# A change to a kernel

A Trainium2 kernel in Tile. Each change is traced through the code before it is run; then its result is given, and at the end why.

## The kernel

This version passes the check below. Parts that the changes do not touch are left out, as marked.

~~~python
import heapq
import random
from contextlib import ExitStack
import concourse.bass as bass
import concourse.tile as tile
from concourse import mybir
from concourse.masks import make_identity, make_upper_triangular
from concourse._compat import with_exitstack
F32 = mybir.dt.float32
AF = mybir.ActivationFunctionType
ALU = mybir.AluOpType
AX = mybir.AxisListType
WS = 7
DISP = 3
NEG = -1e30
HEADS, HD = 4, 32
U_ORDER = (7, 0, 1, 2, 3, 4, 5, 6)
KB = 7
WARM = 12
TOL2 = 2.0 ** -38
KEYS = ('f', 'a', 'k')
class Buf:
    def __init__(self, tag):
        self.tag = tag
        self.place = None
class Step:
    def __init__(self, engine, cost, rank, emit, after, takes, drops, lag):
        self.engine, self.cost, self.rank, self.emit = engine, cost, rank, emit
        self.takes, self.drops, self.lag = takes, drops, lag
        self.tiles = False
        self.then = []
        self.missing = 0
        for a in after:
            if a is not None:
                a.then.append(self)
                self.missing += 1
class Plan:
    HOP = 0.06
    MARGIN = 0.12
    PASSES = 200
    AHEAD = (30.0, 20.0, 10.0, 5.0)
    SWITCH = 0.1
    NEAR = 3.0
    def __init__(self, bufs):
        self.bufs = dict(bufs)
        self.steps = []
    def step(self, engine, cost, rank, emit, after=(), takes=(), drops=(), lag=None):
        if isinstance(cost, tuple):
            cost, lag = cost
        lag = cost if lag is None else lag
        if engine not in ("PE", "SP"):
            lag += self.MARGIN
        s = Step(engine, cost, rank, emit, after, takes, drops, lag)
        s.n = len(self.steps)
        self.steps.append(s)
        return s
    def run(self, missing, then, rank, gate, begin=None, done=None):
        events, ready, busy, tiles = [], {}, {}, {}
        start = [None] * len(self.steps)
        n = 0
        def push(t, kind, s):
            nonlocal n
            n += 1
            heapq.heappush(events, (t, n, kind, s))
# ... lines 65 to 125 left out
        def begin(s):
            takes = [d for d in s.takes if d not in where]
            tags = [d.tag for d in takes]
            if any(len(left[tag]) < tags.count(tag) for tag in tags):
                return False
            for d in takes:
                where[d], before = left[d.tag].pop(0)
                if before is not None:
                    behind.setdefault(s.n, []).extend(users[before])
            return True
        def done(s):
            for d in s.drops:
                count[d] -= 1
                if not count[d]:
                    left[d.tag].append((where[d], d))
# ... lines 141 to 148 left out
        if any(t is None for t in start):
# ... lines 150 to 164 left out
    def emit(self):
# ... lines 166 to 181 left out
        start, self.span, where, _ = best
        for d, place in where.items():
            d.place = place
        for s in sorted(self.steps, key=lambda s: start[s.n]):
            s.emit()
# ... lines 187 to 206 left out
):
    nc = tc.nc
    B, H, W, C = x.shape
    P = 128
    T = H * W
    NCH = P // 4
    CH = T // NCH
    CK = P
    G = 4
    GT = G * CK
    GROUPS = [(t0, [CK] * G) for t0 in range(0, T - GT + 1, GT)]
    GROUPS.append((T // GT * GT, [T % GT]))
    assert T % GT == CK // 2
    NG = len(GROUPS)
    assert (H + DISP) ** 2 + GT <= 8 * 512 and H % NG == 0 and T % NCH == 0 and CH % KB == 0
    SIDE = H + DISP
    NW = W // WS
    WT = WS * WS
    UT = NW * WT
    NU = H // WS
    const = ctx.enter_context(tc.tile_pool(name="const", bufs=1))
    dram = ctx.enter_context(
        tc.tile_pool(name="dram", bufs=1, space=bass.MemoryType.DRAM)
    )
    NJ = CH // KB
    NQ = B // 4
    NS = 8
    x3_d = dram.tile([B * T, C], F32, name="x3_d")
    xs_d = dram.tile([NJ, P, B - 1, KB, NCH], F32, name="xs_d")
    xn_d = {
        key: dram.tile([B - 1, NG - 1, 4, P, P], F32, name=f"xn{key}_d") for key in KEYS
    }
    hold = ctx.enter_context(tc.tile_pool(name="hold", bufs=1))
    xt_bufs = [hold.tile([P, G * NG, C], F32, name=f"xt_buf{i}") for i in range(3)]
    xw_bufs = [hold.tile([P, NU, 512], F32, name=f"xw_buf{i}") for i in range(2)]
    oT_buf0 = hold.tile([P, NU, 512], F32, name="oT_buf0")
    spare = [hold.tile([P, G * NG, C], F32, name=f"spare{i}") for i in range(2)]
    staged = hold.tile([P, CH, NCH], F32, name="staged")
    def group_tokens(g):
        return GROUPS[g][0], GROUPS[g][0] + sum(GROUPS[g][1])
    def chunks_of(g, xt):
        return xt[: GROUPS[g][1][0], G * g : G * g + len(GROUPS[g][1]), :]
    def whole_chunks(g, xt):
        return xt[:, G * g : G * g + len(GROUPS[g][1]), :]
    def tokens_of(g, image):
        t0, t1 = group_tokens(g)
        return image[t0:t1].rearrange("(k p) c -> p k c", p=GROUPS[g][1][0])
    def load_group(b, xt, g, engine):
        engine.dma_start(
            chunks_of(g, xt), tokens_of(g, x[b].rearrange("h w c -> (h w) c"))
        )
    TB = T // 32
    def block_part(to, q):
        return flat(to)[32 * q : 32 * (q + 1), 0:T].rearrange("p (t c) -> p t c", c=32)
    def load_blocks(b, to, q):
        nc.sync.dma_start(
            block_part(to, q),
            x[b]
            .rearrange("h w c -> (h w) c")
            .rearrange("(t p) c -> p t c", p=32)[:, :, 32 * q : 32 * (q + 1)],
        )
    def load_xs(to, m, first, last):
        nc.sync.dma_start(
            to.rearrange("p n c -> p (n c)").rearrange("p (b f) -> p b f", b=B)[
                :, first:last
            ],
            xs_d[m, :, first:last].rearrange("p b k n -> p b (k n)"),
        )
    def last_xs(to, m):
        part = to.rearrange("p n c -> p (n c)").rearrange(
            "p (b k n) -> p b k n", b=B, k=KB
        )[:, B - 1]
        nc.gpsimd.tensor_copy(part, staged[:, KB * m : KB * (m + 1), :])
    def flat(to):
        dims = " ".join("abc"[: len(to.shape) - 1])
        return to.rearrange(f"p {dims} -> p ({dims})")
    def load_x3(to, m, first, last):
        src = x3_d.rearrange("(g q j) c -> q g (j c)", q=P, j=CH)
        nc.sync.dma_start(
            flat(to)[:, 0 : NQ * KB * C].rearrange("p (g f) -> p g f", g=NQ)[
                :, first:last
            ],
            src[:, first:last, KB * C * m : KB * C * (m + 1)],
        )
    s0 = ExitStack()
    front = s0.enter_context(tc.tile_pool(name="front", bufs=1))
    ident = const.tile([P, P], F32, name="ident")
    make_identity(nc, ident)
    mhalf = const.tile([P, 1], F32, name="mhalf")
    nc.gpsimd.memset(mhalf, -0.5)
    mean_sb = front.tile([P, P], F32, name="mean_sb")
    nc.gpsimd.memset(mean_sb, 1.0 / C)
    pb_sb = front.tile([P, WT], F32, name="pb_sb")
# ... lines 300 to 302 left out
    def constant(name, shape, src, queue=nc.sync, pool=front):
        to = pool.tile(shape, F32, name=name)
        queue.dma_start(to, src)
        return to
    gavg_sb = constant("gavg_sb", [P, P], group_avg)
    wqkv_sb = constant("wqkv_sb", [P, 3 * P], w_qkv)
    wmask_sb = constant("wmask_sb", [P, 2, NW, WT], win_mask)
    nc.sync.dma_start(pb_sb[0:WT, :], pos_bias)
    nc.sync.dma_start(pb_sb[64 : 64 + WT, :], pos_bias)
    wout_sb = constant("wout_sb", [P, P], w_out)
    bout_sb = constant("bout_sb", [P, C], b_out.partition_broadcast(P))
    raw = front.tile([P, GT], F32, name="raw")
# ... lines 315 to 319 left out
    causal_sb = front.tile([P, P], F32, name="causal_sb")
# ... lines 321 to 324 left out
    bqk_neg = front.tile([P, 2], F32, name="bqk_neg")
    bqk_one = front.tile([P, 2], F32, name="bqk_one")
    awc_sb = front.tile([P, 3 * P], F32, name="awc_sb")
    fwTc_sb = front.tile([P, P], F32, name="fwTc_sb")
    bst = const.tile([P, B * NS, 6], F32, name="bst")
    def stir(to, n):
        for _ in range(n):
            nc.tensor.matmul(to, ident, ident, start=True, stop=True)
    with ExitStack() as s1:
        keep = s1.enter_context(tc.tile_pool(name="keep", bufs=1))
        work = s1.enter_context(tc.tile_pool(name="work", bufs=2))
        small = s1.enter_context(tc.tile_pool(name="small", bufs=4))
        def bank(buf, p, *dims):
            n = 1
            for m in dims:
                n *= m
            v = banks[buf.place][:p, 0:n]
            return v.rearrange("p (a b) -> p a b", a=dims[0]) if len(dims) > 1 else v
        owned = {}
        def own(buf, *shape):
            key = buf.tag, buf.place
            if key == ("A", 0):
                return raw.rearrange("p (k c) -> p k c", k=G)
            if key not in owned:
                owned[key] = keep.tile(list(shape), F32, name=f"{buf.tag}_{buf.place}")
            return owned[key]
        AT_SPARE = {"xm": 0, "xp": 3}
        def at_spare(buf):
            k = AT_SPARE[buf.tag] + buf.place
            if k >= NG:
                return flat(xw_bufs[k - NG])[:, NU * 512 - GT :]
            return flat(spare[1])[:, GT * k : GT * (k + 1)]
        NQ2 = 64 + WT
        psum = bass.MemoryType.PSUM
        ps = s1.enter_context(tc.tile_pool(name="ps", bufs=1, space=psum))
        BK = 512
        pairs = [ps.tile([P, 2, BK], F32, name=f"pair{i}") for i in range(2)]
        banks = [ps.tile([P, BK], F32, name=f"bank{i}") for i in range(3)]
        state_bank = ps.tile([P, C + 1], F32, name="state_bank")
        for pair in pairs:
            nc.vector.memset(pair, 0.0)
        p_bufs = []
        for i in range(2):
            pb = keep.tile([P, 2, NW, 64], F32, name=f"p_buf{i}")
            nc.gpsimd.memset(pb[..., WT:], 0.0)
            p_bufs.append(pb)
        x_bufs = []
        for i in range(2):
            if i:
                xb = flat(oT_buf0)[:, NU * 512 - 64 * NW :]
                xb = xb.rearrange("p (w k) -> p w k", w=NW)
            else:
                xb = keep.tile([P, NW, 64], F32, name=f"x_buf{i}")
            nc.gpsimd.memset(xb[..., WT:], 0.0)
            x_bufs.append(xb)
        q_bufs = []
        for i in range(2):
            qb = keep.tile([P, UT], F32, name=f"q_buf{i}")
            q_bufs.append(qb)
        v_bufs = []
        for i in range(2):
            vb = keep.tile([P, G, C + 1], F32, name=f"v_buf{i}")
# ... lines 387 to 391 left out
        plan = Plan(
            {
# ... lines 394 to 404 left out
                "s": 2,
                "pT": 1,
                "xn": 1,
                "xnT": 1,
# ... lines 409 to 417 left out
        SLOT = 13.0
        LEAD = 2.6
        made = {}
        def with_bias():
            wm = wmask_sb.rearrange("p a w k -> p (a w) k")
            nc.vector.tensor_tensor(
                wm, wm, pb_sb.unsqueeze(1).to_broadcast([P, 2 * NW, WT]), ALU.add
            )
        def biases_qk():
            nc.vector.tensor_scalar(bqk_neg, bqk_sb, -1.0, None, ALU.mult)
            nc.vector.tensor_scalar(bqk_one, bqk_sb, 1.0, None, ALU.add)
        def centre(w, to, n, after):
            o, bc = {}, Buf("b")
            def means():
                o["pc"] = bank(bc, P, n)
                nc.tensor.matmul(o["pc"], mean_sb, w, start=True, stop=True)
            def less():
                nc.vector.tensor_tensor(to, w, o["pc"], ALU.subtract)
                nc.vector.tensor_scalar(to, to, float(C) ** 0.5, None, ALU.mult)
            s = plan.step("PE", 0.7, -1.0, means, [after], takes=[bc])
            return plan.step("DVE", 1.2, -1.0, less, [s], drops=[bc, weights])
        weights = Buf("A")
        s = issued = plan.step("SP", 0.1, -1.0, lambda: None, takes=[weights], lag=19.0)
        made["mask"] = plan.step("DVE", 1.6, -1.0, with_bias, [s])
        made["bqk"] = plan.step("DVE", 0.3, 0.5, biases_qk, [s])
        made["awc"] = centre(awT_sb, awc_sb, 3 * P, s)
        made["fwTc"] = centre(fwT_sb, fwTc_sb, P, s)
        def load(b, rank, paced):
            t = {"xt": xt_bufs[b % 3]}
            bufs = [Buf(f"xt{NG * (b % 3) + g}") for g in range(NG)]
            if b == 0:
                first = plan.step("SP", 0.1, rank, lambda: None, takes=bufs)
                parts = []
                for g in range(NG):
                    parts.append(
                        plan.step(
                            "SP", 0.1, rank, lambda: None, [first], lag=4.8 + 0.8 * g
                        )
                    )
                loads[b] = parts
                return t, bufs, parts
            parts = []
            for g in range(NG):
                after = [issued] if b < 3 else [loads[b - 3][g]]
                if b == 2:
                    def touch(g=g):
                        nc.gpsimd.memset(t["xt"][0:1, G * g, 0:1], 0.0)
# ... lines 465 to 469 left out
                def emit(g=g):
                    load_group(b, t["xt"], g, nc.sync)
                parts.append(
                    plan.step(
                        "SP",
# ... lines 475 to 477 left out
                        after,
                        takes=[bufs[g]],
                        lag=6.0 if b < 3 else 5.0,
                    )
                )
            loads[b] = parts
            return t, bufs, parts
        loads = {}
        def load_turned(b, rank):
            buf = Buf("spare")
            parts = []
            for q in range(4):
                parts.append(
                    plan.step(
                        "SP",
                        2.4,
                        rank + q,
                        lambda q=q: load_blocks(b, spare[0], q),
                        [issued, *parts[-1:]],
                        takes=[buf],
                        lag=12.0 if b < 3 else 7.0,
                    )
                )
            return buf, parts
        def transpose_group(pt, xg):
            for cc in range(xg.shape[1]):
                nc.tensor.transpose(
                    pt[:, CK * cc : CK * (cc + 1)], xg[:, cc, :], ident
                )
        def part(g, full, mini):
            return full if g < NG - 1 else mini
        def held_by(steps, t0, t1):
            return steps[t0 // GT : (t1 - 1) // GT + 1]
        def image_rows(xw_buf):
            return flat(xw_bufs[xw_buf.place])[:, 0 : SIDE * SIDE].rearrange(
                "p (y c) -> p y c", y=SIDE
            )
        def turned(b, t, loaded, xw_buf, rank):
# ... lines 516 to 519 left out
            R = H // NG
# ... lines 521 to 524 left out
                def turn_rows(j=j):
                    n = R * W
                    nc.vector.transpose(
                        image_rows(xw_buf)[:, R * j : R * (j + 1), 0:W],
                        flat(spare[0])[:, n * j : n * (j + 1)],
                    )
# ... lines 531 to 542 left out
            for g in range(0 if b else NG):
                bt = Buf("b")
                rk = rank + SLOT * 6.0 * g / NG
                def turn(g=g, bt=bt):
                    t0, t1 = group_tokens(g)
                    xg = whole_chunks(g, t["xt"])
                    pt = bank(bt, P, CK * xg.shape[1])
                    o[g] = pt[:, 0 : t1 - t0]
                    transpose_group(pt, xg)
                def copy(g=g):
                    xw = image_rows(xw_buf)
                    t0, t1 = group_tokens(g)
                    at = t0
                    while at < t1:
                        y, c = divmod(at, W)
                        m = 0 if c else (t1 - at) // W
                        n = m * W if m else min(W - c, t1 - at)
                        src = o[g][:, at - t0 : at - t0 + n]
                        if m:
                            src = src.rearrange("p (y c) -> p y c", y=m)
                            nc.scalar.copy(xw[:, y : y + m, 0:W], src)
                        else:
                            nc.scalar.copy(xw[:, y, c : c + n], src)
                        at += n
                pe = plan.step(
                    "PE",
                    part(g, (0.44, 0.60), (0.11, 0.28)),
                    rk,
                    turn,
                    [loaded[g]],
                    takes=[bt, xw_buf],
                )
                cp = plan.step(
                    "ACT",
                    part(g, (0.58, 0.71), (0.15, 0.28)),
                    rk,
                    copy,
                    [pe],
                    drops=[bt],
# ... lines 582 to 584 left out
            for j in range(NG):
                def stat(j=j):
                    if o["st"] is None:
                        o["st"] = small.tile(
                            [P, NG, 6], F32, tag="gst", name=f"gst_{b}", bufs=2
                        )
                    rows = image_rows(xw_buf)[:, R * j : R * (j + 1), 0:W]
                    nc.vector.bn_stats(o["st"][:, j, :], rows)
# ... lines 593 to 604 left out
            def again():
                xw = image_rows(xw_buf)
                nc.gpsimd.tensor_copy(xw[:, 0:H, W:SIDE], xw[:, 0:H, 0:DISP])
                nc.gpsimd.tensor_copy(xw[:, H:SIDE, :], xw[:, 0:DISP, :])
            def mean():
                o["mv"] = small.tile([P, 2], F32, tag="mv", name=f"mv_{b}", bufs=2)
                nc.vector.bn_aggr(o["mv"], o["st"].rearrange("p g s -> p (g s)"))
            def group_mean():
                if b == 0:
                    stir(state_bank[:, 0:P], 6)
                o["pg"] = bank(bg, P, 1)
                nc.tensor.matmul(o["pg"], gavg_sb, o["mv"][:, 0:1], start=True, stop=True)
            def spread():
                o["gm"] = small.tile([P, 1], F32, tag="gm", name=f"gm_{b}", bufs=2)
                nc.vector.tensor_scalar(o["gm"], o["pg"], -1.0, None, ALU.mult)
                d = small.tile([P, 1], F32, tag="gd", name=f"gd_{b}", bufs=2)
                nc.vector.tensor_scalar(d, o["pg"], o["mv"][:, 0:1], None, ALU.subtract)
                o["q"] = small.tile([P, 1], F32, tag="gq", name=f"gq_{b}", bufs=2)
                nc.vector.tensor_scalar(
                    o["q"], d, d, o["mv"][:, 1:2], ALU.mult, ALU.add
                )
            def group_var():
                if b == 0:
                    stir(state_bank[:, 0:P], 3)
                o["pv"] = bank(bv, P, 1)
                nc.tensor.matmul(o["pv"], gavg_sb, o["q"], start=True, stop=True)
            def eps():
                o["ve"] = small.tile([P, 1], F32, tag="gve", name=f"gve_{b}", bufs=2)
                nc.vector.tensor_scalar(o["ve"], o["pv"], 1e-5, None, ALU.add)
            def root():
                o["rs"] = small.tile([P, 1], F32, tag="grs", name=f"grs_{b}", bufs=2)
                nc.gpsimd.tensor_tensor(o["rs"], o["ve"], mhalf, ALU.pow)
            def shift():
                if b == 0:
                    stir(state_bank[:, 0:P], 6)
                o["nb"] = small.tile([P, 1], F32, tag="gnb", name=f"gnb_{b}", bufs=2)
                nc.gpsimd.tensor_tensor(o["nb"], o["gm"], o["rs"], ALU.mult)
            s = plan.step("DVE", (0.26, 0.35), rk, mean, stats)
            s = plan.step("PE", (0.15, 0.29), rk, group_mean, [s], takes=[bg])
            s = plan.step("DVE", (0.49, 0.57), rk, spread, [s], drops=[bg])
            s = plan.step("PE", (0.16, 0.32), rk, group_var, [s], takes=[bv])
            s = plan.step("DVE", (0.06, 0.15), rk, eps, [s], drops=[bv])
            s = plan.step("POOL", (0.52, 0.55), rk, root, [s])
# ... lines 648 to 650 left out
        def row_parts(u):
            y0 = WS * u + DISP
            if y0 + WS <= H:
                return ((0, y0, WS),)
            return ((0, y0, H - y0), (H - y0, 0, WS - (H - y0)))
        last_turn = [None, None]
        last_score = [None, None]
        last_value = [None, None]
        def window_row(b, u, i, o, t, taken, normed, xw_buf, oT_buf, rank):
            n = f"{b}_{u}"
            d = {}
            bq, bk, bv = Buf("b"), Buf("b"), Buf("b")
            kT, v, s, pT = Buf("kT"), Buf("v"), Buf("s"), Buf("pT")
            asc, apt, apa = Buf("a"), Buf("a"), Buf("a")
            qT = q_bufs[i % 2]
            pr = p_bufs[i % 2]
            nb = 2 * NW
            def gather_windows():
                y = DISP + WS * u
                d["xk"] = x_bufs[i % 2]
                nc.scalar.activation(
                    d["xk"][:, :, 0:WT].rearrange("p w (i j) -> p w i j", i=WS),
                    image_rows(xw_buf)[:, y : y + WS, DISP:SIDE].rearrange(
                        "p i (w j) -> p w i j", w=NW
                    ),
                    AF.Identity,
                    bias=o["nb"],
                    scale=o["rs"],
                )
            def proj(j, key, buf):
                xk = d["xk"][:, :, 0:WT]
                d[key] = bank(buf, P, NW, WT)
                nc.tensor.matmul(
                    d[key], wqkv_sb[:, j * P : (j + 1) * P], xk, start=True, stop=True
                )
            def q_out():
                nc.scalar.activation(
                    qT,
                    d["pq"].rearrange("p w k -> p (w k)"),
                    AF.Copy,
                    scale=HD**-0.5,
                )
            def k_out():
                d["kT"] = own(kT, P, UT)
                nc.scalar.copy(d["kT"], d["pk"].rearrange("p w k -> p (w k)"))
            def values():
                d["pv"] = bank(bv, P, NW // 2, P)
                for w2 in range(NW // 2):
                    nc.tensor.matmul(
                        d["pv"][:, w2, :],
                        d["xk"][:, 2 * w2 : 2 * w2 + 2, :].rearrange(
                            "p w k -> p (w k)"
                        ),
                        wqkv_sb[:, 2 * P : 3 * P],
                        start=True,
                        stop=True,
                    )
            def v_out():
                d["v"] = own(v, P, NW // 2, P)
                nc.scalar.copy(d["v"], d["pv"])
            def scores():
                sc = pairs[asc.place]
                d["sc"] = sc
                for w in range(NW):
                    for hh in range(2):
                        for hp in range(2):
                            r = HD * (2 * hp + hh)
                            nc.tensor.matmul(
                                sc[64 * hh : 64 * hh + WT, hp, w * WT : (w + 1) * WT],
                                qT[r : r + HD, w * WT : (w + 1) * WT],
                                d["kT"][r : r + HD, w * WT : (w + 1) * WT],
                                start=True,
                                stop=True,
                            )
            def masked():
                d["s"] = own(s, P, 2, NW, WT)
                mask = wmask_sb[:, 1 if u == NU - 1 else 0]
                nc.vector.tensor_tensor(
                    d["s"].rearrange("p h w k -> p h (w k)"),
                    d["sc"][:, :, 0:UT],
                    mask.rearrange("p w k -> p (w k)")
                    .unsqueeze(1)
                    .to_broadcast([P, 2, UT]),
                    ALU.add,
                )
                d["sf"] = d["s"].rearrange("p h w k -> p (h w) k")
            def maxima():
                d["mx"] = small.tile([P, nb], F32, tag="mx", name=f"mx_{n}")
                nc.vector.tensor_reduce(d["mx"], d["sf"], AX.X, ALU.max)
            def minus():
                nc.gpsimd.tensor_tensor(
                    d["sf"],
                    d["sf"],
                    d["mx"].unsqueeze(2).to_broadcast([P, nb, WT]),
                    ALU.subtract,
                )
            prf = pr.rearrange("p h w k -> p (h w) k")[:, :, 0:WT]
            def expo():
                nc.scalar.activation(prf, d["sf"], AF.Exp)
            def sums():
                d["sm"] = small.tile([P, nb], F32, tag="sm", name=f"sm_{n}")
                nc.vector.tensor_reduce(d["sm"], prf, AX.X, ALU.add)
                d["rc"] = small.tile([P, nb], F32, tag="rc", name=f"rc_{n}")
                nc.vector.reciprocal(d["rc"], d["sm"])
            def scaled():
                nc.gpsimd.tensor_tensor(
                    prf, prf, d["rc"].unsqueeze(2).to_broadcast([P, nb, WT]), ALU.mult
                )
            def turn():
                pt = pairs[apt.place].rearrange("p h (w q) -> p h w q", w=NW // 2)
                d["pt"] = pt
                for hp in range(2):
                    for w2 in range(NW // 2):
                        nc.tensor.transpose(
                            pt[:, hp, w2, 0:NQ2],
                            pr[0:NQ2, hp, 2 * w2 : 2 * w2 + 2, :].rearrange(
                                "p w k -> p (w k)"
                            ),
                            ident[0:NQ2, 0:NQ2],
                        )
            def turn_out():
                d["pT"] = own(pT, P, 2, NW // 2, P)
                nc.scalar.copy(d["pT"][..., 0:NQ2], d["pt"][..., 0:NQ2])
            def mix():
                pa = pairs[apa.place]
                d["pa"] = pa
                for w2 in range(NW // 2):
                    for h in range(HEADS):
                        for par in range(2):
                            a = 64 * par
                            nc.tensor.matmul(
                                pa[HD * h : HD * (h + 1), par, w2 * WT : (w2 + 1) * WT],
                                d["v"][a : a + WT, w2, HD * h : HD * (h + 1)],
                                d["pT"][
                                    a : a + WT, h // 2, w2, 64 * (h % 2) : 64 * (h % 2) + WT
                                ],
                                start=True,
                                stop=True,
                            )
            def mix_out():
                if "oT" not in t:
                    t["oT"] = flat(oT_buf0)
                rows = t["oT"][:, DISP : DISP + T].rearrange(
                    "p (y w q j) -> p q w y j", y=H, w=NW // 2, q=2
                )
                first = t["oT"][:, 0:T].rearrange("p (y c) -> p y c", y=H)
                last = NW // 2 - 1
                for par in range(2):
                    src = d["pa"][:, par, 0 : UT // 2].rearrange(
                        "p (w i j) -> p w i j", w=NW // 2, i=WS
                    )
                    for i0, y0, m in row_parts(u):
                        at, ys = slice(i0, i0 + m), slice(y0, y0 + m)
                        pieces = [(rows[:, 0, :, ys], src[:, :, at])]
# ... lines 805 to 811 left out
                        for to, piece in pieces:
                            nc.scalar.copy(to, piece)
            st = plan.step
            xk = st("ACT", (0.48, 0.59), rank, gather_windows, [*taken, *normed, last_value[i % 2]], drops=[xw_buf])
            pq = st("PE", (0.67, 0.83), rank, lambda: proj(0, "pq", bq), [xk, last_score[i % 2]], takes=[bq])
            q = st("ACT", (0.48, 0.59), rank, q_out, [pq], drops=[bq])
            pk = st("PE", (0.67, 0.83), rank, lambda: proj(1, "pk", bk), [pq], takes=[bk])
            k = st("ACT", (0.48, 0.59), rank, k_out, [pk], takes=[kT], drops=[bk])
            pv = st("PE", (0.89, 1.06), rank, values, [pk], takes=[bv])
            last_value[i % 2] = pv
            vo = st("ACT", (0.48, 0.59), rank, v_out, [pv], takes=[v], drops=[bv])
            sc = st("PE", (0.88, 0.95), rank, scores, [q, k, last_turn[i % 2]], takes=[asc], drops=[kT])
            last_score[i % 2] = sc
            m = st("DVE", (0.88, 0.97), rank, masked, [sc, None if b else made["mask"]], takes=[s], drops=[asc])
            m = st("DVE", (0.87, 0.96), rank, maxima, [m])
            m = st("POOL", (1.47, 1.51), rank, minus, [m])
            e = st("ACT", (0.77, 0.88), rank, expo, [m], drops=[s])
            m = st("DVE", (1.17, 1.26), rank, sums, [e])
            m = st("POOL", (1.48, 1.52), rank, scaled, [m])
            tu = st("PE", (0.77, 0.94), rank, turn, [m], takes=[apt])
            last_turn[i % 2] = tu
            tu = st("ACT", (0.81, 0.92), rank, turn_out, [tu], takes=[pT], drops=[apt])
            mi = st("PE", (0.74, 0.81), rank, mix, [tu, vo], takes=[apa], drops=[pT, v])
            sc.tiles = mi.tiles = True
            cost = (0.91, 1.04) if u < NU - 1 else (1.47, 1.65)
            return st("ACT", cost, rank, mix_out, [mi], takes=[oT_buf], drops=[apa])
        last_pd = [[], []]
        chain = {"state": None, "kept": None, "buf": None, "project": None, "a": None, "f": None, "k": None}
        def blocks_moved(key, b, g):
            return key in KEYS and b < B - 1 and g < NG - 1
        def through_dram(key, b, g, src, xp, rank, after, drops):
            there = xn_d[key][b, g]
            runs = there.rearrange("s (q i) r -> i (s q) r", q=4)
            def away():
                nc.sync.dma_start(
                    there.rearrange("s p r -> p s r"),
                    src().rearrange("p (s r) -> p s r", s=4),
                )
            def back():
                for s4 in range(4):
                    to = at_spare(xp)[32 * s4 : 32 * (s4 + 1)]
                    if key == "k":
                        to = to.rearrange("i (n c) -> i n c", c=32)
                        part = runs[:, :, 32 * s4 : 32 * (s4 + 1)]
                    else:
                        to = to.rearrange("i (q r) -> i q r", q=4)
                        part = there[s4].rearrange("(q i) r -> i q r", q=4)
                    nc.sync.dma_start(to, part)
            s = plan.step("SP", 0.7, rank, away, after, drops=drops, lag=5.5)
            return plan.step("SP", 1.6, rank, back, [s], takes=[xp], lag=5.5 + (0.5 if key == "k" else 0.0))
        def layer_scale(t, g, d, key, rank, after, to, drops=()):
# ... lines 863 to 867 left out
            def stats():
                st6 = small.tile([P, G, 6], F32, tag="lst", name=f"lst_{n}")
                d["st"] = st6[:np, :nk]
                for cc in range(nk):
                    nc.vector.bn_stats(d["st"][:, cc, :], xg[:, cc, :])
            def join():
                s6 = d["st"].rearrange("p c s -> p s c")
                dm = small.tile([P, G], F32, tag="ld", name=f"ld_{n}")[:np, :nk]
                v = small.tile([P, G], F32, tag="lv", name=f"lv_{n}")[:np, :nk]
# ... lines 877 to 881 left out
                rs = small.tile([P, G], F32, tag="lrs", name=f"lrs_{n}")
# ... lines 883 to 886 left out
            def scale():
                if blocks:
# ... lines 889 to 895 left out
                    return
                d["xn"] = own(xn, P, G, C)[:, :nk]
                (nc.vector if end else nc.gpsimd).tensor_tensor(
                    d["xn"][:np],
# ... lines 900 to 902 left out
                )
            def turn():
                if end:
                    stir(state_bank[:, 0:P], 7 if nk > 1 else 3)
                pt = bank(bt, P, nk * CK)
                d["pt"] = pt[:, 0 : nk * np]
                transpose_group(pt, d["xn"])
            def out():
                d["xT"] = own(to, P, GT)
                nc.scalar.copy(d["xT"][:, : nk * np], d["pt"])
            def turn_blocks():
                d["xT"] = own(to, P, GT)
                nc.vector.transpose(
                    d["xT"].rearrange("p (k s i) -> p k s i", k=G, s=4),
                    at_spare(xp).rearrange("p (q k c) -> p k q c", q=4, k=G),
                )
# ... lines 919 to 921 left out
            cost = part(g, (1.01, 1.05), (0.36, 0.40))
            sc = plan.step(
                "DVE" if end else "POOL",
                part(g, (0.68, 0.77), (0.20, 0.28)) if end else cost,
# ... lines 926 to 931 left out
            if blocks:
                s = through_dram(key, t["b"], g, lambda: d["xm"], xp, rank, [sc], [xn])
                s = plan.step(
                    "DVE",
# ... lines 936 to 942 left out
                chain[key] = s
                return s, sc
            s = plan.step(
                "PE",
                part(g, (0.44, 0.60), (0.11, 0.28)),
                rank,
                turn,
                [sc],
                takes=[bt],
                drops=[xn],
# ... lines 953 to 962 left out
            chain[key] = s
            return s, sc
        def store(b, g, t, done, xt_buf, rank):
            def emit():
                nc.sync.dma_start(
                    tokens_of(g, x3_d[T * b : T * (b + 1)]), chunks_of(g, t["xt"])
                )
# ... lines 970 to 980 left out
        def token_group(b, g, i, t, turned_x, rows_done, oT_buf, xt_buf, rank):
# ... lines 982 to 989 left out
            def plus_bias():
                nc.gpsimd.tensor_tensor(
                    xg,
                    xg,
                    bout_sb[:np].unsqueeze(1).to_broadcast([np, nk, C]),
                    ALU.add,
                )
            def project():
                po = bank(bo, P, nk, C)
                d["po"] = po[:np]
                for cc in range(nk):
                    nc.tensor.matmul(
                        po[:, cc, :],
                        t["oT"][:, t0 + CK * cc : t0 + CK * (cc + 1)],
                        wout_sb,
                        start=True,
                        stop=True,
                    )
            def plus_attention():
                nc.vector.tensor_tensor(xg, d["po"], xg, ALU.add)
            bo = Buf("b")
            s0 = st("POOL", part(g, (1.23, 1.27), (0.40, 0.45)), rank - SLOT, plus_bias, [turned_x, None if b else issued])
            s1 = st(
                "PE",
                part(g, (0.89, 1.05), (0.22, 0.38)),
                rank,
# ... lines 1016 to 1024 left out
            def feature(j):
                key = f"f{j}"
                bp, r, f = Buf("b"), Buf("r"), Buf(key)
                def proj():
                    d[f"p{j}"] = bank(bp, P, nt)
                    nc.tensor.matmul(
                        d[f"p{j}"],
                        awc_sb[:, j * P : (j + 1) * P],
                        d["xT"][:, :nt],
                        start=True,
                        stop=True,
                    )
                def relu():
                    d[f"r{j}"] = own(r, P, GT)[:, :nt]
                    nc.scalar.activation(
                        d[f"r{j}"],
                        d[f"p{j}"],
                        AF.Relu,
                        bias=bqk_neg[:, j : j + 1],
                        scale=-1.0,
                    )
                def expo():
                    nc.scalar.activation(d[f"r{j}"], d[f"r{j}"], AF.Exp, scale=-1.0)
                def larger():
                    d[key] = own(f, P, GT)
                    nc.vector.scalar_tensor_tensor(
                        d[key][:, :nt],
                        d[f"p{j}"],
                        bqk_one[:, j : j + 1],
                        d[f"r{j}"],
                        ALU.add,
                        ALU.max,
                    )
                p = st("PE", part(g, (0.86, 1.02), (0.17, 0.33)), rank, proj, [xo, *first], takes=[bp], drops=[xnT])
                s = st("ACT", part(g, (0.58, 0.69), (0.22, 0.31)), rank, relu, [p], takes=[r])
                s = st("ACT", part(g, (0.53, 0.63), (0.16, 0.26)), rank, expo, [s])
# ... lines 1061 to 1064 left out
            def chunk(f, cc):
                return f[:, CK * cc : CK * (cc + 1)]
            def values():
                pv = bank(bv, P, nk, C)
                d["pv"] = pv[:np]
                for cc in range(nk):
                    nc.tensor.matmul(
                        pv[:, cc, :],
                        chunk(d["xT"], cc),
                        awc_sb[:, 2 * P : 3 * P],
                        start=True,
                        stop=True,
                    )
            def v_out():
                nc.vector.tensor_tensor(
                    v1[:np, :nk, 0:C],
                    d["pv"],
                    bv_sb[:np].unsqueeze(1).to_broadcast([np, nk, C]),
                    ALU.add,
                )
# ... lines 1085 to 1087 left out
            def turn_k():
                d["pk"] = bank(bk, P, nk, C)
                for cc in range(nk):
                    nc.tensor.transpose(d["pk"][:, cc, :], chunk(d["f1"], cc), ident)
            def k_out():
                d["k"] = own(k, P, G, C)
                nc.scalar.copy(d["k"], d["pk"])
            def turn_blocks():
                d["k"] = own(k, P, G, C)
                nc.vector.transpose(d["k"].rearrange("p k c -> p (k c)"), at_spare(xp))
# ... lines 1098 to 1114 left out
            def products():
                d["pA"] = bank(bA, P, nk, np)
                for cc in range(nk):
                    nc.tensor.matmul(
                        d["pA"][:, cc, :],
                        chunk(d["f1"], cc),
                        chunk(d["f0"], cc)[:, :np],
                        start=True,
                        stop=True,
                    )
            def A_out():
                d["A"] = own(A, P, G, CK)[:, :nk]
                nc.vector.tensor_tensor(
                    d["A"][:, :, :np],
                    d["pA"],
                    causal_sb[:, :np].unsqueeze(1).to_broadcast([P, nk, np]),
                    ALU.mult,
                )
# ... lines 1133 to 1135 left out
            def attend(cc):
                c = G * g + cc
                if cc == 0:
                    d["pn"] = pairs[apn.place]
                to = d["pn"][:, cc // 2, (C + 1) * (cc % 2) : (C + 1) * (cc % 2 + 1)]
                if c > 0:
                    nc.tensor.matmul(
                        to, chunk(d["f0"], cc), t["states"][c], start=True, stop=False
                    )
                nc.tensor.matmul(
                    to, d["A"][:, cc, :], v1[:, cc, :], start=c == 0, stop=True
                )
            def gather(cc):
                c = G * g + cc
                if c == 0:
                    t["pd"] = state_bank
                nc.tensor.matmul(
                    t["pd"],
                    d["k"][:, cc, :],
                    v1[:, cc, :],
                    start=c == 0,
                    stop=True,
                    skip_group_check=True,
                )
            def copy_state(cc, buf):
                c = G * g + cc
                state = own(buf, P, C + 1)
                nc.scalar.copy(state, t["pd"])
                t.setdefault("states", {})[c + 1] = state
# ... lines 1165 to 1201 left out
            def divisors():
                na, ni = max(nk // 2, 1), min(nk, 2)
                pn4 = d["pn"][:np, 0:na, 0 : ni * (C + 1)].rearrange(
                    "p a (i c) -> p a i c", i=ni
                )
                d["pn4"] = pn4
                den = small.tile([P, 2, 2], F32, tag="den", name=f"den_{n}")
                den = den[:np, 0:na, 0:ni]
                nc.vector.tensor_scalar(den, pn4[:, :, :, C], 1e-6, None, ALU.add)
                rd = small.tile([P, 2, 2], F32, tag="rd", name=f"rd_{n}")
                d["rd"] = rd[:np, 0:na, 0:ni]
                nc.vector.reciprocal(d["rd"], den)
            def update():
                for cc in range(nk):
                    nc.vector.scalar_tensor_tensor(
                        xg[:, cc, :],
                        d["pn4"][:, cc // 2, cc % 2, 0:C],
                        d["rd"][:, cc // 2, cc % 2 : cc % 2 + 1],
                        xg[:, cc, :],
                        ALU.mult,
                        ALU.add,
                    )
# ... lines 1224 to 1229 left out
            def whole():
                d["pw"] = bank(bw, P, nt)
                nc.tensor.matmul(d["pw"], fwTc_sb, df["xT"][:, :nt], start=True, stop=True)
# ... lines 1233 to 1259 left out
        def store_inputs(b, t, done, rank):
            def emit():
                nc.sync.dma_start(
                    xs_d[:, :, b].rearrange("m p k n -> p m (k n)"),
                    t["xsT"].rearrange("p (m k) n -> p m (k n)", k=KB),
                )
            return plan.step(
                "SP", 4.0, rank, emit, done, drops=[t["xs_buf"]], lag=8.0
            )
        bss = []
        most = (B - 1) / B
        bma = const.tile([P, 2], F32, name="bma")
        def most_stats():
            n = (B - 1) * NS
            nc.vector.bn_aggr(bma, bst[:, 0:n].rearrange("p g s -> p (g s)"))
            nc.vector.tensor_scalar(
                bma[:, 1:2], bma[:, 1:2], most, 1e-5, ALU.mult, ALU.add
            )
        stored, xs_stored, turns = {}, [], None
        for b in range(B):
# ... lines 1280 to 1308 left out
            R = NCH // NS
            for j in range(NS):
                def batch_stats(b=b, j=j, t=t):
                    nc.vector.bn_stats(
                        bst[:, b * NS + j, :], t["xsT"][:, :, R * j : R * (j + 1)]
                    )
# ... lines 1315 to 1331 left out
        def fetch(kind, m, first, last, after, tag=None):
            def emit():
                if tag is not None and tag[:2] == "xt":
                    ahead[kind][m] = xt_bufs[int(tag[2:])]
                elif tag in ("spare0", "spare1"):
                    ahead[kind][m] = spare[int(tag[5:])]
                elif tag is not None:
                    ahead[kind][m] = {
                        "xw": xw_bufs,
                        "oT": [oT_buf0],
                    }[tag][takes[0].place]
                (load_xs if kind == "xs" else load_x3)(ahead[kind][m], m, first, last)
# ... lines 1344 to 1354 left out
        def x3_until(b):
            return [s for c in range(b) for s in stored[c]]
        def xs_until(b):
            return xs_stored[:b]
# ... lines 1359 to 1364 left out
        before = [s for b in range(B - 3, B) for s in loads[b]]
# ... lines 1366 to 1378 left out
        def sigmoid_table():
            nc.scalar.activation(early, mhalf, AF.Sigmoid)
        early = const.tile([P, 1], F32, name="early")
# ... lines 1382 to 1384 left out
        bmb = const.tile([P, 2], F32, name="bmb")
        nc.vector.bn_aggr(bmb, bst[:, (B - 1) * NS :].rearrange("p g s -> p (g s)"))
        bd = const.tile([P, 1], F32, name="bd")
        nc.vector.tensor_tensor(bd, bmb[:, 0:1], bma[:, 0:1], ALU.subtract)
        bvar = const.tile([P, 1], F32, name="bvar")
# ... lines 1390 to 1392 left out
        bq = const.tile([P, 1], F32, name="bq")
        nc.vector.scalar_tensor_tensor(bq, bd, most / B, bd, ALU.mult, ALU.mult)
        bsc = const.tile([P, 1], F32, name="bsc")
        nc.vector.tensor_tensor(bsc, bq, bvar, ALU.add)
        nc.gpsimd.tensor_tensor(bsc, bsc, mhalf, ALU.pow)
        bmean = const.tile([P, 1], F32, name="bmean")
# ... lines 1399 to 1402 left out
        bsh = const.tile([P, 1], F32, name="bsh")
# ... lines 1404 to 1406 left out
    SEG = NCH
    GB = B // 2
# ... lines 1409 to 1412 left out
    with ExitStack() as s2:
        rin = s2.enter_context(tc.tile_pool(name="rin", bufs=1))
        ryo = s2.enter_context(tc.tile_pool(name="ryo", bufs=2))
        y0 = rin.tile([P, B, SEG], F32, name="y0")
        yend = rin.tile([P, B, SEG], F32, name="yend")
        nc.gpsimd.memset(y0, 0.0)
        psum = bass.MemoryType.PSUM
        ps_s = s2.enter_context(tc.tile_pool(name="ps_s", bufs=1, space=psum))
        ps_o = s2.enter_context(tc.tile_pool(name="ps_o", bufs=2, space=psum))
        z_bufs = [
            ps_s.tile([P, 2, GB, SEG], F32, name=f"z_buf{i}") for i in range(6)
# ... lines 1424 to 1435 left out
        stir(ps_o.tile([P, P], F32, tag="o", name="stirred"), 12)
# ... lines 1437 to 1441 left out
        xs_ring += [rin.tile([P, G * NG, C], F32, name=f"xs_ring{i}") for i in range(2)]
        x3_ring = [ahead["x3"][m] for m in range(3)]
        x3_ring += [rin.tile([P, NQ, KB, C], F32, name=f"x3_ring{i}") for i in range(2)]
        NX, N3 = len(xs_ring), len(x3_ring)
        def xs_of(m):
            to = ahead["xs"][m] if m >= NJ - 2 else xs_ring[m % NX]
            return to.rearrange("p n c -> p (n c)").rearrange(
                "p (b k n) -> p b k n", b=B, k=KB
            )
        def x3_of(m):
            to = flat(x3_ring[m % N3])[:, 0 : NQ * KB * C]
            return to.rearrange("p (g k c) -> p g k c", g=NQ, k=KB)
# ... lines 1454 to 1468 left out
        def step(z, y_prev, y):
            if y_prev is not None:
                nc.tensor.matmul(
                    z, fvT_sb, y_prev, start=False, stop=True, skip_group_check=True
                )
            nc.scalar.activation(y, z, AF.Sigmoid, bias=bsh)
        def segments(n, prev):
# ... lines 1476 to 1483 left out
            def load_inputs(m):
                if m not in ahead["xs"] or n != "a" and m < NJ - 2:
                    load_xs(xs_ring[m % NX], m, 0, B - 1)
                    last_xs(xs_ring[m % NX], m)
            def load_layer(m):
                first = NQ - 1 if n == "a" and m in ahead["x3"] else 0
                load_x3(x3_ring[m % N3], m, first, NQ)
            blocks = {}
            def turned_half(at, h):
                m, k = at
                y = blocks[at]
                if h == 0:
                    blocks["po"] = ps_o.tile([P, NQ, C], F32, tag="o", name=f"pot_{n}{m}_{k}")
                for q in range(NQ // 2 * h, NQ // 2 * (h + 1)):
                    nc.tensor.transpose(
                        blocks["po"][:, q, :],
                        y[:, 4 * q : 4 * (q + 1), :].rearrange("p b s -> p (b s)"),
                        ident,
                    )
# ... lines 1503 to 1526 left out
            for p, (j, ns, slot, warming) in enumerate(pairs):
                y = ryo.tile([P, 2, B, SEG], F32, tag="y", name=f"y_{n}_{p}")
# ... lines 1529 to 1563 left out
        d = ryo.tile([P, 2, B, SEG], F32, tag="y", name="seam")[:, 0, :, 0 : SEG - 1]
# ... lines 1565 to 1569 left out
        cnt = rin.tile([P, 1], F32, name="seam_count")
        nc.vector.tensor_reduce(cnt, d, AX.XY, ALU.add)
        ones = rin.tile([P, 1], F32, name="ones")
        nc.vector.memset(ones, 1.0)
        pc = ps_o.tile([1, 1], F32, tag="o", name="pc")
        nc.tensor.matmul(pc, cnt, ones, start=True, stop=True)
        bad = rin.tile([1, 1], mybir.dt.int32, name="bad")
# ... lines 1577 to 1626 left out
def _program(arrays):
    import concourse.bacc as bacc
    nc = bacc.Bacc("TRN2", target_bir_lowering=False, num_devices=1)
    args = [
        nc.dram_tensor(n, a.shape, mybir.dt.from_np(a.dtype), kind="ExternalInput").ap()
        for n, a in arrays.items()
    ]
    shape = arrays["in_x_dram"].shape
    args.append(nc.dram_tensor("out_0_dram", shape, F32, kind="ExternalOutput").ap())
    with tile.TileContext(nc) as tc:
        tile_conv_attn_hybrid(tc, *args)
    return nc
def kernel(**inputs):
    from concourse.bass_utils import run_bass_kernel_spmd as run
    arrays = _arrays(inputs)
    r = run(_program(arrays), [arrays], core_ids=[0])
    return r.results[0]["out_0_dram"]
~~~

## The check

Each version is built for the chip and then run in the instruction-level simulator with its race detector on. The run must end, and the outputs must be finite and agree with the reference within bounds. A version can fail by a data race, a semaphore race, a deadlock, NaN or inf, wrong values, a read of memory that it has not written, or a refusal by the build. The simulator fills memory that was never written with NaN and refuses most reads of bytes that still belong to an earlier tile. Tile gives a tile its slot at its first write; tiles of one tag take their slots in the order in which the code first writes them, while other ready work may be reordered; a deadlock over slots is found when the kernel is built.

## Change 1, to the kernel above

~~~diff
--- before.py
+++ after.py
@@ -493,7 +493,7 @@
                         2.4,
                         rank + q,
                         lambda q=q: load_blocks(b, spare[0], q),
-                        [issued, *parts[-1:]],
+                        [issued, *(parts[-1:] if b > 1 else [])],
                         takes=[buf],
                         lag=12.0 if b < 3 else 7.0,
                     )
@@ -759,18 +759,23 @@
             def turn():
                 pt = pairs[apt.place].rearrange("p h (w q) -> p h w q", w=NW // 2)
                 d["pt"] = pt
-                for hp in range(2):
-                    for w2 in range(NW // 2):
-                        nc.tensor.transpose(
-                            pt[:, hp, w2, 0:NQ2],
-                            pr[0:NQ2, hp, 2 * w2 : 2 * w2 + 2, :].rearrange(
-                                "p w k -> p (w k)"
-                            ),
-                            ident[0:NQ2, 0:NQ2],
-                        )
+                for w2 in range(NW // 2):
+                    for hp in range(2):
+                        for hh in range(2):
+                            q, bank2 = 64 * hh, (hp + hh) % 2
+                            nc.tensor.transpose(
+                                pt[:, bank2, w2, q : q + WT],
+                                pr[q : q + WT, bank2, 2 * w2 : 2 * w2 + 2, :].rearrange(
+                                    "p w k -> p (w k)"
+                                ),
+                                ident[q : q + WT, q : q + WT],
+                            )
             def turn_out():
                 d["pT"] = own(pT, P, 2, NW // 2, P)
-                nc.scalar.copy(d["pT"][..., 0:NQ2], d["pt"][..., 0:NQ2])
+                def heads(v):
+                    v = v.rearrange("p h w (i q) -> p (h w) i q", i=2)
+                    return v[..., 0:WT]
+                nc.scalar.copy(heads(d["pT"]), heads(d["pt"]))
             def mix():
                 pa = pairs[apa.place]
                 d["pa"] = pa
@@ -828,11 +833,11 @@
             e = st("ACT", (0.77, 0.88), rank, expo, [m], drops=[s])
             m = st("DVE", (1.17, 1.26), rank, sums, [e])
             m = st("POOL", (1.48, 1.52), rank, scaled, [m])
-            tu = st("PE", (0.77, 0.94), rank, turn, [m], takes=[apt])
-            last_turn[i % 2] = tu
-            tu = st("ACT", (0.81, 0.92), rank, turn_out, [tu], takes=[pT], drops=[apt])
+            tu = st("PE", (0.40, 0.50), rank, turn, [m], takes=[apt])
+            last_turn[i % 2] = tp = tu
+            tu = st("ACT", (0.72, 0.83), rank, turn_out, [tu], takes=[pT], drops=[apt])
             mi = st("PE", (0.74, 0.81), rank, mix, [tu, vo], takes=[apa], drops=[pT, v])
-            sc.tiles = mi.tiles = True
+            sc.tiles = mi.tiles = tp.tiles = True
             cost = (0.91, 1.04) if u < NU - 1 else (1.47, 1.65)
             return st("ACT", cost, rank, mix_out, [mi], takes=[oT_buf], drops=[apa])
         last_pd = [[], []]
~~~

### Trace

1. The diff, hunk by hunk.
- `load_turned`: the edge from each part to the previous part stays only for `b > 1`. It touches plan steps on SP, `spare[0]` and the buffer tag `spare`.
- `turn`: eight 113-row transposes become sixteen 49-row ones at start partitions 0 and 64, with a new bank index `bank2`. It touches `pairs[apt.place]` (two PSUM banks), `pr` and `ident`.
- `turn_out`: the copy `[..., 0:NQ2]` becomes two runs of 49 columns per block.
- Plan: new costs for the two steps, `last_turn[i % 2] = tp = tu`, and `tp.tiles = True`.

2. Sizes. The asserts and the `T % GT == CK // 2` tail fit H = W = 56: T = 3136 = 6·512 + 64, NW = 8, WT = 49, NW // 2 = 4. H and W are not printed, so these are working numbers, but the row and bank pattern below does not depend on them. A pair is `[P, 2, BK]` with BK = 512 fp32, so its two middle indices are two separate 2 KiB banks.

3. `load_turned`: can parts be emitted out of order, or take the buffer twice? `begin` filters `takes` with `if d not in where`, so only the first part takes a slot. The starting ranks are `rank + q`, so by these part 0 is preferred among ready SP steps, then 1, 2 and 3. Each part writes its own partitions, `32 * q : 32 * (q + 1)`, so the four DMAs do not overlap. The edge was a planning edge; the semaphores come from Tile's tracking of the emitted accesses. Which parts the reader `turn_rows` lists as predecessors is partly left out in `turned`, so that point stays unseen; the printed lines show no fault here.

4. Are the new operands legal and the values right? For hh = 1 the input is `pr[64:113, bank2, 2*w2:2*w2+2, :]`, which is 49 partitions by 128 columns. The identity is `ident[64:113, 64:113]`, a 49×49 diagonal block at the same start partition. The output is `pt[:, bank2, w2, 64:113]`, 128 partitions by 49 fp32 columns inside one bank. Start partitions 0 and 64 are allowed row positions. Source and destination both use `bank2`, so head 2·bank2 + hh still lands at `[bank2, w2, 64*hh]`, where `mix` reads it with `h // 2` and `64 * (h % 2)`. The four (hp, hh) combinations give (q, bank) = (0,0), (64,1), (0,1), (64,0): every one once.

5. Columns 49..63 of each block are no longer written in `pt` by this step. Does anything read them? `heads` splits 128 into `(i q)` with i = 2 and keeps `0:WT`, so it reads 0..48 and 64..112 only. The merge `(h w)` is regular: in `pt`, h steps 512 and w steps 128, and 4·128 = 512; `pT` has the same shape. `mix` reads `64 * (h % 2) : 64 * (h % 2) + WT`, the same columns. Partitions 49..63 of the output come from `pr[..., WT:]`, which is memset to zero. No unwritten read follows.

6. Now the row tiles. The old transposes read 113 partitions from 0, so they used the whole row span and ran one after another in one tile position. The new ones read 49 partitions at 0 (row groups 0–1) or at 64 (row groups 2–3). The Trainium skill's TensorE page says that matmuls in distinct row groups run concurrently, starting about 4 ns apart, though they start and end in program order.

7. By-hand run. w2 = 0:
- M0: rows 0, bank 0
- M1: rows 64, bank 1
- M2: rows 0, bank 1
- M3: rows 64, bank 0

w2 = 1 begins M4: rows 0, bank 0, and M5: rows 64, bank 1. The last trip, w2 = 3, is M12 to M15 with the same four pairs. All outputs cover 128 partitions, so all four quadrants of the named bank.

8. Does the `bank2` swap keep different row tiles off one bank? Within M0/M1 and M2/M3 it does: banks 0/1 and 1/0. Across the boundaries it does not: M1 and M2 are rows 64 and rows 0, both in bank 1; M3 and M4 are rows 64 and rows 0, both in bank 0. M2 needs only the row groups that M0 used; M1 started after M0 and ends after it, so M2 can start while M1 still writes bank 1. There are seven such boundaries per window row.

9. What could order M1 before M2? Both are on PE and write disjoint columns of one PSUM tile, and nothing in `turn` puts a wait between them. Program order gives start order and end order, not exclusion in time. The Trainium skill's PSUM page states that two TensorE writes from different row tiles of one tiling mode into one bank × quadrant raise the collision, and that keeping them apart is up to software.

10. Comparison with the other tiled steps. In `mix`, row `a = 64 * par` always goes to bank `par`, so one bank has one row tile. In `scores`, row `HD * (2*hp + hh)` goes to bank hp, partitions from `64 * hh`: each bank × quadrant belongs to one row tile, (0 and 32 share bank 0 but in different quadrants). The new `turn` is the only one where one bank × quadrant receives both row tiles.

11. Plan changes. `tp.tiles = True` changes only the planner's handling, in `run`, which is partly left out. `last_turn` still names the PE step, so `scores` waits for the same step as before. The costs alter the emission order. No deadlock appears in the printed lines.

12. Weighing. Values, shapes and initialisation hold. The remaining fault is M1 against M2 and its repeats: two row tiles writing one bank with nothing between them. It occurs in every window row. The uncertainty is whether the overlap of a few nanoseconds is counted as a conflict. The forecast is that the run will stop at a PSUM bank conflict in `turn`.

Verdict before the run: it fails with a data race (chance of passing: 35 in 100).

### Result

The version failed with a data race.

~~~text
PsumBankConflict: PSUM bank conflict (core 0): PE WRITE(pair0_145) and the earlier PE WRITE(pair0_145) both use PSUM bank 1, partitions 0-31, and nothing orders them: the earlier instruction is PE instruction #134 and engine PE is only synchronized with PE instructions through #123. PSUM collision: two Tensor Engine matmuls from different row tiles (stationary operands at SBUF partitions 64 and 0, tiling mode 64x128) write the same PSUM bank quadrant (partitions 0-127 and 0-127) without ordering. The PE array runs different row tiles of one tiling mode concurrently; on trn2 this is NRT error 1004 (PSUM_COLLISION) at 4 or more fp32 columns per matmul and silently wrong sums at 1-2 columns.
Prior Instruction I-412 :  PE Matmult out=[dt.float32@pair0_145_set+576:[[1024, 128], [1, 49]]] in=[dt.float32@ident_80_set+8256:[[128, 49], [1, 49]], dt.float32@p_buf0_153_set+66048:[[1024, 49], [1, 128]]] start_tensor_calc=True stop_tensor_calc=True is_transpose=True tile_size=(64, 128) tile_position=(64, 0) 
Current Instruction I-413 :  PE Matmult out=[dt.float32@pair0_145_set+512:[[1024, 128], [1, 49]]] in=[dt.float32@ident_80_set:[[128, 49], [1, 49]], dt.float32@p_buf0_153_set+512:[[1024, 49], [1, 128]]] start_tensor_calc=True stop_tensor_calc=True is_transpose=True tile_size=(64, 128) tile_position=(0, 0) 
~~~

## Trying a fix

Steps 8 and 9 found it: I-412 is M1 (`pair0_145` offset 576, rows 64) and I-413 is M2 (offset 512, rows 0), both in bank 1, set off by `(hp + hh) % 2`. A repair can give each row tile its own bank and make `mix` follow.

~~~diff
--- before.py
+++ after.py
@@ -763,8 +763,8 @@
                     for hp in range(2):
                         for hh in range(2):
-                            q, bank2 = 64 * hh, (hp + hh) % 2
+                            q, at = 64 * hh, 64 * hp
                             nc.tensor.transpose(
-                                pt[:, bank2, w2, q : q + WT],
-                                pr[q : q + WT, bank2, 2 * w2 : 2 * w2 + 2, :].rearrange(
+                                pt[:, hh, w2, at : at + WT],
+                                pr[q : q + WT, hp, 2 * w2 : 2 * w2 + 2, :].rearrange(
                                     "p w k -> p (w k)"
                                 ),
@@ -788,5 +788,5 @@
                                 d["v"][a : a + WT, w2, HD * h : HD * (h + 1)],
                                 d["pT"][
-                                    a : a + WT, h // 2, w2, 64 * (h % 2) : 64 * (h % 2) + WT
+                                    a : a + WT, h % 2, w2, 64 * (h // 2) : 64 * (h // 2) + WT
                                 ],
                                 start=True,
~~~

Rows 0 now write only bank 0 and rows 64 only bank 1, so queue order suffices within each. Head 2·hp + hh lands at `[hh, w2, 64 * hp]`, which `mix` reads as `h % 2` and `64 * (h // 2)`; `heads` still copies every written column. The sixteen transposes and their alternation stay. A pair's next user waits for the copy out. The remaining risk is a fault the stop hid, in the planner's new order or the freed `load_turned` parts. Chance of passing: 88 in 100.

The patched version passed the check.

The pass bears out the one-bank-per-row-tile layout together with the new index in `mix`, without a chip run. The patch cures the fault: it adds no wait and gives up neither the sixteen short transposes nor their alternation of rows 0 and 64. The freed `load_turned` parts, the planner's costs and `tp.tiles` passed only together with it, so none is proven alone.

## Why change 1 failed

The deciding rule is printed in the message and on the Trainium skill's PSUM page: TensorE writes from different row tiles of one tiling mode must not overlap in one PSUM bank and quadrant, and ordering them is left to software.

In the kernel before the change, `pr[0:NQ2, ...]` had 113 rows from partition 0, so all its transposes shared one row tile position.

A chip would be expected to raise the error too: that page gives error 1004 as measured at 4 or more fp32 columns per matmul, and these writes have 49. This kernel on a chip: not run.

The trace in hindsight. Steps 7 to 9 decided it, and they hold: the order of banks and rows, the M1/M2 pair, and the missing wait. The message names that pair. The seven boundaries run from M1/M2 to M13/M14.

The doubt in step 12, whether an overlap of a few nanoseconds counts, is settled for the checker. Steps 3 and 11 rested partly on left-out lines of `turned` and `run`. The failing run does not test them. The patched version keeps both the `load_turned` edit and `tp.tiles` and passes, which agrees with those steps without testing either hunk alone. Step 2's H and W were working numbers; 49 columns and a bank step of 512 agree with the message.

To carry over. When TensorE matmuls or transposes run in different row tiles, list the row tile and PSUM bank of each successive instruction, across the boundaries between loop trips too, and check that no bank and quadrant receives two row tiles of one tiling mode without a wait or an explicit drain between them.
